# A change to a kernel

A Trainium2 kernel in raw Bass. Each change is traced through the code before it is run; then its result is given, and at the end why.

## The inputs

From the reference program:

~~~python
kernel_name = 'mk_prb_d1_jaxref_r8_59ca1d'
~~~

The reference program's inputs, by name, type and shape:

~~~text
L0_attn_x: float32 [4, 1024, 128]
L0_attn_Wq: float32 [128, 128]
L0_attn_bq: float32 [128]
L0_attn_Wk: float32 [128, 32]
L0_attn_bk: float32 [32]
L0_attn_Wv: float32 [128, 32]
L0_attn_bv: float32 [32]
L0_attn_Wo: float32 [128, 128]
L0_attn_bo: float32 [128]
L0_attn_g1: float32 [128]
L0_attn_b1: float32 [128]
L0_attn_Wf1: float32 [128, 512]
L0_attn_bf1: float32 [512]
L0_attn_Wf2: float32 [512, 128]
L0_attn_bf2: float32 [128]
L0_attn_g2: float32 [128]
L0_attn_b2: float32 [128]
L0_ffn_wqkv: float32 [2, 128, 1536]
L0_ffn_q_scale: float32 [2, 64]
L0_ffn_k_scale: float32 [2, 64]
L0_ffn_wo: float32 [2, 512, 128]
L0_ffn_ln_g: float32 [2, 128]
L0_ffn_ln_b: float32 [2, 128]
L0_ffn_w1: float32 [2, 128, 682]
L0_ffn_b1: float32 [2, 682]
L0_ffn_w2: float32 [2, 341, 128]
L0_ffn_b2: float32 [2, 128]
~~~

## The kernel

This version passes the check below. Parts that the changes do not touch are left out, as marked.

~~~python
from contextlib import ExitStack
import concourse.bass as bass
from concourse import mybir
F32 = mybir.dt.float32
F32R = mybir.dt.float32r
BF16 = mybir.dt.bfloat16
I32 = mybir.dt.int32
ALU = mybir.AluOpType
ACT = mybir.ActivationFunctionType
AX_X = mybir.AxisListType.X
P = 128
BATCH, T, D = 4, 1024, 128
TILES = T // P
CH = 512
CHUNKS = T // CH
TPC = CH // P
LAYERS = 2
A_KV, A_GRP, A_HD, A_WIN, A_FF = 4, 4, 8, 32, 4
B_H, B_HD, B_WIN = 8, 64, 64
B_QK = 2 * B_H * B_HD // P
# ... lines 21 to 52 left out
def qk_tile(k):
    return (k + 4) % B_QK
# ... lines 55 to 63 left out
def program(nc, x, wa, wo, wf1, wf2, wvr, vec, wb, wob, w1, w2, tabs, ident, center, ones, sum_heads, cbf, out):
    ctx = ExitStack()
    with ctx:
        def sb(name, shape, dt=F32):
            return ctx.enter_context(nc.sbuf_tensor(name, shape, dt))
        def sem(name):
            return ctx.enter_context(nc.semaphore(name))
# ... lines 71 to 83 left out
        ones_s = sb("ones_s", [P, P])
        sum_s = sb("sum_s", [P, 2, 32])
        eps_s = sb("eps_s", [P, 1])
        inv_norm = sb("inv_norm", [P, CHUNKS, TPC, 4, 4])
        CB = cbf.shape[1]
        cbf_s = sb("cbf_s", [P, CB], BF16)
        o = 0
        identb = cbf_s[:, 0:128]
        o = 128
        amask, o = [cbf_s[:, o:o + 512], cbf_s[:, o + 512:o + 1024]], o + 1024
        wmask, o = [cbf_s[:, o:o + 512], cbf_s[:, o + 512:o + 1024]], o + 1024
        seln = cbf_s[0:24, o:o + 512]
        o += 512
        assert o == CB
        xn_tok = sb("xn_tok", [P, TILES, D])
        xn_stat = sb("xn_stat", [P, TILES, 2])
        xT = sb("xT", [P, T + 1])
        aT = sb("aT", [P, T])
        hTz = sb("hTz", [P, A_WIN + T])
        hT = hTz[:, A_WIN:]
        with (nc.sbuf_tensor("qZ", [P, T // A_WIN, A_GRP, A_WIN], F32) as qZ, nc.sbuf_tensor("kD", [P, T], F32) as kD,
              nc.sbuf_tensor("O_sb", [P, 2, A_W, A_KV, A_HD], F32) as O_sb,
              nc.sbuf_tensor("OT", [P, TILES, P], F32) as OT, nc.sbuf_tensor("H_sb", [P, 2, CH], F32) as H_sb):
            pass
        qk = sb("qk", [P, B_QK, T])
        vB = sb("vB", [P, TILES, B_H * B_HD])
        vS = sb("vS", [P, TILES, B_H * B_HD])
        vbd = vS[:, 4:8, :].rearrange("p a (w g e) -> p (a w) g e", g=A_KV, e=2 * A_E)
        x_tok = vS[:, 2:4, :].rearrange("p a (t d) -> p (a t) d", d=D)
        hA = sb("hA", [P, T])
        oT = sb("oT", [P, 4, T])
        with nc.sbuf_tensor("a_prob", [P, 4, CH], F32) as a_prob, nc.sbuf_tensor("a_probT", [P, 4, CH], F32) as a_probT:
            pass
        with nc.sbuf_tensor("prob", [P, 2, 2, 4, P], F32) as prob, nc.sbuf_tensor("probT", [P, 2, 2, 4, P], F32) as probT:
            pass
        raw = sb("raw", [P, 4, CH])
        rot = sb("rot", [P, 4, CH])
        sq = sb("sq", [P, 4, CH])
        pc = sb("pc", [P, 2, CH])
        ps_ = sb("ps_", [P, 2, CH])
        pm = vS[:, TILES - 2:TILES, :]
        ss = vS[:, TILES - 2:TILES, :]
        rT = sb("rT", [24, 2, CH], BF16)
        a_rec = sb("a_rec", [P, A_KV, A_W])
        gel = pm
        stat = sb("stat", [P, TILES, 6])
        mv = sb("mv", [P, TILES, 2])
        nw = sb("nw", [P, 4, 64])
        rsp = sb("rsp", [P, 2, TPC, 24], BF16)
        a_max = sb("a_max", [P, 4, A_W])
        negb = sb("negb", [P, 2, 2, 4])
        sumb = sb("sumb", [P, 2, 2, 4])
        recb = sb("recb", [P, 2, 2, 4])
        bank = ctx.enter_context(nc.psum_tensor("bank", [P, 8, 512], F32))
        s_bank = [bank[:, 0:2, :], bank[:, 2:4, :]]
        turn_bank, head_bank = (bank[:, 4, :], bank[:, 5, :]), (bank[:, 6, :], bank[:, 7, :])
        early = bank[:, 6, :]
        tab_a_in = sem("rotation_tables_a_loaded")
        tab_b_in = sem("rotation_tables_b_loaded")
        late_in = sem("later_weights_loaded")
        s_load = sem("weights_loaded")
        first_x = sem("first_x_loaded")
        setup_v = sem("setup_vector")
        setup_p = sem("setup_pool")
        setup_mm = sem("setup_products")
        setup_link = sem("setup_step")
        first = s_load.num
        x_in = sem("x_loaded")
        next_in = sem("next_x_loaded")
        v_shifted = sem("values_shifted")
        win_scored = sem("window_scores_ready")
        win_max = sem("window_maxima_ready")
        win_exp = sem("window_probs_ready")
        win_rec = sem("window_sums_inverted")
        win_norm = [sem("window_probs_scaled_vector"), sem("window_probs_scaled_pool")]
        win_turned = sem("window_probs_turned")
        win_laid = [sem("turned_probs_copied_vector"), sem("turned_probs_copied_scalar")]
        win_heads = sem("window_heads_ready")
        tok_norm = sem("tokens_normed")
        mm_full = sem("product_ready")
        drained = [sem(f"bank{b}_drained") for b in range(RING)]
        raw_rdy = sem("raw_copied")
        prod_rdy = sem("rotary_products")
        sum_rdy = sem("rotated")
        ss_done = sem("squares_summed")
        sums_copied = sem("sums_of_squares_copied")
        side_full = sem("norms_spread_aside")
        side_free = sem("keys_scaled_aside")
        sums_turned = sem("sums_of_squares_turned")
        rot_rdy = [sem(f"rows_exchanged{s}") for s in range(4)]
        rsp_rdy = sem("norms_split")
        rt_full = sem("norms_turned")
        rt_rdy = sem("norms_copied")
        shift_rdy = sem("shifted")
        on_rdy = sem("heads_copied")
        q_apart = [sem("query_heads_apart_scalar"), sem("query_heads_apart_vector")]
        a_val = sem("group_values_ready")
        a_vlaid = sem("group_values_copied")
        a_scored = sem("group_scores_ready")
        a_less = sem("group_scores_less_maxima")
        a_exp = sem("group_probs_ready")
        a_turned = sem("group_probs_turned")
        a_laid = sem("turned_group_probs_copied")
        a_heads = sem("group_heads_ready")
        a_zero = sem("group_values_zeroed")
        a_ones = sem("group_ones_set")
        a_rows = sem("group_heads_copied")
        a_token = sem("group_heads_by_token")
        a_even = sem("group_heads_normalised")
        a_back = sem("group_heads_turned")
        a_kept = sem("turned_group_heads_copied")
        rstd_rdy = sem("rstd_ready")
        hn_rdy = sem("ln_ready")
        fin_rdy = sem("branches_added")
        out_rdy = sem("out_ready")
        out_done = sem("out_stored")
        early_sum = sem("first_head_sum_ready")
        early_added = sem("first_head_sum_added")
        early_cen = sem("first_centred_ready")
        early_copied = sem("first_centred_copied")
        early_mean = sem("first_variance_ready")
        early_log = sem("first_variance_log")
        v_link = sem("vector_step")
        last = v_link.num
        def xc(c):
            return xT[:, 1 + c * CH:1 + (c + 1) * CH]
        def cc(c):
            return slice(c * CH, (c + 1) * CH)
        biases = [(wa_s[:, at:at + P], V_B1, dst) for at, dst in ((WA_Q, V_BQ), (WA_QR, V_BQR), (WA_K, V_BK), (WA_KR, V_BKR))]
        biases += [(wf1_s[:, f * P:(f + 1) * P], V_B2, V_BF1 + f) for f in range(4)]
        for l in range(LAYERS):
            for half in range(2):
                for f, (s, w) in enumerate(HID_T):
                    biases.append((w1_s[:, l, half * HID + s:half * HID + s + w], V_L + l * VL_N + VL_B,
                                   V_L + l * VL_N + VL_B1 + half * 3 + f))
        NB = len(biases)
        wvr_s = aT[:, 0:P]
        def tokens(dram, b):
            return dram[bass.ds(b, 1), :, :].rearrange("a (t p) d -> p (a t) d", p=P)
# ... lines 223 to 240 left out
        def token_moments(dve, link):
            for t in range(TILES):
                ins = dve.bn_stats(stat[:, t, :], xn_tok[:, t, :])
            link(ins)
            for t in range(TILES):
                ins = dve.bn_aggr(mv[:, t, :], stat[:, t, :])
            link(ins)
            inv_root(dve, link, mv[:, :, 1], EPS, ALU.add, TILES)
        def norm_tokens(dve, link):
            token_moments(dve, link)
            for t in range(TILES):
# ... lines 252 to 254 left out
        def keep_moments(dve, link):
            token_moments(dve, link)
            dve.tensor_copy(xn_stat[:, :, 0], mv[:, :, 0])
            link(dve.tensor_copy(xn_stat[:, :, 1], nw[:, 1, 0:TILES]))
        with nc.Block() as block:
            @block.sync
            def _(sp):
                sp.dma_start(xn_tok[:, :, :], tokens(x, 0)).then_inc(first_x, 16)
                for dst, src in ((wa_s[:, :], wa), (vec_s[:, :], vec), (wo_s[:, :, :], wo), (wf1_s[:, :], wf1),
                                 (wvr_s, wvr), (w1_s[:, :, :], w1)):
                    sp.dma_start(dst, src).then_inc(s_load, 16)
                sp.dma_start(tab_s[:, 4:6, :], tabs[:, 4:6, :]).then_inc(tab_a_in, 16)
                sp.dma_start(wb_s[:, :, :], wb).then_inc(late_in, 16)
                sp.dma_start(tab_s[:, 0:4, :], tabs[:, 0:4, :]).then_inc(tab_b_in, 16)
# ... lines 269 to 276 left out
            def _(pool):
                pool.memset(vS[0:64, 0, :], 0.0).then_inc(setup_p, 1)
# ... lines 279 to 285 left out
                    pe.matmul(bank[0:w.shape[1], 0, n:n + 1], w, vec_s[:, b:b + 1], start=True, stop=True)
                pe.matmul(bank[:, 0, NB:NB + 1], wvr_s, vec_s[:, V_B1:V_B1 + 1],
                          start=True, stop=True).then_inc(setup_mm, 1)
                pe.wait_ge(setup_v, 1)
                for j in range(A_GRP):
                    mm = pe.matmul(bank[:, 1, 0:1], wo_s[:, j, :], bias[:, V_BVR:V_BVR + 1],
                                   start=(j == 0), stop=(j == A_GRP - 1))
                mm.then_inc(setup_mm, 1)
            @block.vector
            def _(dve):
                dve.wait_ge(first_x, 16)
                link = linker(dve, setup_link)
                norm_tokens(dve, link)
                keep_moments(dve, link)
                dve.wait_ge(s_load, 16 * 11)
                dve.wait_ge(setup_mm, 1)
                dve.tensor_tensor(bias[:, V_BVR:V_BVR + 1], bank[:, 0, NB:NB + 1], vec_s[:, V_BVR:V_BVR + 1],
                                  ALU.add).then_inc(setup_v, 1)
                for n, (w, _, dst) in enumerate(biases):
                    m = w.shape[1]
                    dve.tensor_tensor(bias[0:m, dst:dst + 1], bank[0:m, 0, n:n + 1], vec_s[0:m, dst:dst + 1],
                                      ALU.add).then_inc(setup_v, 1)
                dve.tensor_scalar(wa_s[:, :], wa_s[:, :], vec_s[:, V_G1:V_G1 + 1], None, ALU.mult).then_inc(setup_v, 1)
                dve.tensor_scalar(wf1_s[:, :], wf1_s[:, :], vec_s[:, V_G2:V_G2 + 1], None,
                                  ALU.mult).then_inc(setup_v, 1)
                for l in range(LAYERS):
                    g = V_L + l * VL_N + VL_G
                    dve.tensor_scalar(w1_s[:, l, :], w1_s[:, l, :], vec_s[:, g:g + 1], None,
                                      ALU.mult).then_inc(setup_v, 1)
                dve.wait_ge(setup_mm, 2)
                dve.tensor_tensor(bias[:, V_BO:V_BO + 1], bank[:, 1, 0:1], vec_s[:, V_BO:V_BO + 1],
                                  ALU.add).then_inc(setup_v, 1)
        def pair(br, c, k):
            return c * 2 + k if br < 0 else 4 + br * 16 + c * 8 + k
        def taken(eng, i):
            eng.wait_ge(drained[i % RING], i // RING + 1)
        def use_wait(eng, i):
            if i >= RING:
                eng.wait_ge(drained[i % RING], i // RING)
        h_tok = oT[:, 0, :].rearrange("p (t d) -> p t d", d=D)
        def ln_n(name, c):
            return {"a_ln": 0, "ln0": 1, "ln1": 2}[name] * CHUNKS + c
        def values_use(br, t):
            return USE0[f"v{br}{t // TPC}"] + t % TPC
        RAW0 = {0: 2, 1: 2 + 16}
        def on(l, t):
            return l * TILES + t
        def apart_at(c, j):
            return qZ[:, c * CH // A_WIN:(c + 1) * CH // A_WIN, j, :]
        def query_norm(t):
            return inv_norm[:, t // TPC, t % TPC, :, 2:4]
        def wide(ap):
            return ap.unsqueeze(2).to_broadcast([P, 4, P])
        with nc.Fori(0, BATCH) as b:
            with nc.Block() as block:
                out_b = tokens(out, b)
                @block.sync
                def _(sp):
                    sp.wait_ge(tok_norm, TILES)
                    sp.wait_ge(mm_full, 4)
                    sp.dma_start(xn_tok[:, :, :], tokens(x, b + 1)).then_inc(next_in, 16)
                    for jb in range(LAYERS * CHUNKS * B_QK):
                        l, slot = jb // (CHUNKS * B_QK), jb % 4
                        sp.wait_ge(raw_rdy, RAW0[l] + jb % (CHUNKS * B_QK) + 1)
                        if jb >= 4:
# ... lines 351 to 366 stand in the diff
                        sp.wait_ge(out_rdy, c + 1)
                        sp.dma_start(out_b[:, c * TPC:(c + 1) * TPC, :],
                                     x_tok[:, c * TPC:(c + 1) * TPC, :]).then_inc(out_done, 16)
                    sp.wait_ge(out_done, 16 * CHUNKS)
                @block.gpsimd
                def _(pool):
                    pool.memset(vbd[:, :, :, :], 0.0).then_inc(a_zero, 1)
                    pool.wait_ge(a_zero, 1)
                    for half in range(2):
                        pool.memset(vbd[64 * half:64 * half + 64, :, :, A_E * half + A_HD:A_E * half + A_HD + 1],
                                    1.0).then_inc(a_ones, 1)
                        pool.wait_ge(a_ones, half + 1)
                    for br in (-1, 0, 1):
                        for c in range(CHUNKS):
                            for k in range(2 if br < 0 else B_QK):
                                j = pair(br, c, k)
                                if br < 0:
                                    taken(pool, USE0["a_proj"] + c * 4 + 2 * k)
                                    taken(pool, USE0["a_proj"] + c * 4 + 2 * k + 1)
                                    dst = sq[:, c, :] if k else kD[:, cc(c)]
                                else:
                                    continue
                                pool.tensor_tensor(dst, pc[:, j % 2, :], ps_[:, j % 2, :],
                                                   ALU.add).then_inc(sum_rdy, 1)
                        for t in range(TILES if br >= 0 else 0):
                            n = on(br, t)
                            pool.wait_ge(win_rec, n + 1)
                            p = prob[:, t % 2, 1, :, :]
                            pool.tensor_tensor(p, p, wide(recb[:, t % 2, 1, :]), ALU.mult).then_inc(win_norm[1], 1)
                @block.tensor
                def _(pe):
                    def product(i, parts, signal=True):
                        use_wait(pe, i)
                        m = parts[0][0].shape[1]
                        n = parts[0][1].shape[1]
                        for q, (lhs, rhs) in enumerate(parts):
                            mm = pe.matmul(bank[0:m, i % RING, 0:n], lhs, rhs, start=(q == 0),
                                           stop=(q == len(parts) - 1))
                        mm.then_inc(mm_full, 1)
                    def group_scores(n, pieces):
                        if n == 0:
                            pe.wait_ge(sum_rdy, pair(-1, CHUNKS - 1, 0) + 1)
                            for i in range(USE0["a_wo"] - RING, USE0["a_wo"]):
                                taken(pe, i)
                        else:
                            if n >= 4:
                                pe.wait_ge(a_less, n + pieces - 4)
                        c = n // A_KV // 2
                        pe.wait_ge(q_apart[0], c + 1)
                        pe.wait_ge(q_apart[1], c + 1)
                        for m in range(n, n + pieces):
                            pe.matmul(bank[:, m % 4, :], identb, amask[m < A_KV], start=True, stop=False,
                                      skip_group_check=True)
                        for w in range(A_W):
                            for m in range(n, n + pieces):
                                g = m % A_KV
                                r = slice(32 * g, 32 * g + 32)
                                q0 = (m // A_KV * A_W + w) * A_WIN
                                k0 = max(q0 - A_WIN, 0)
                                n0 = (w + 1) * 2 * A_WIN - (q0 + A_WIN - k0)
                                mm = pe.matmul(bank[:, m % 4, n0:(w + 1) * 2 * A_WIN], qZ[r, q0 // A_WIN, :, :].rearrange("p j q -> p (j q)"),
                                               kD[r, k0:q0 + A_WIN], start=False, stop=(w == A_W - 1),
                                               skip_group_check=True)
                        mm.then_inc(a_scored, 1)
                    def group_turn(n):
# ... lines 432 to 461 left out
                                              O_sb[:, quarter % 2, 4 * t:4 * t + 4, :, :].rearrange("p w g d -> p (w g d)"),
                                              ident_s[:, :])
                        mm.then_inc(a_back, 1)
                    def attention():
                        group_scores(0, 2)
                        for n in range(A_PIECES + 8):
                            if n % 2 == 0 and n + 2 < A_PIECES:
                                group_scores(n + 2, 2)
                            if 4 <= n < A_PIECES + 4:
                                group_weigh(n - 4)
                            if 2 <= n < A_PIECES + 2:
                                group_turn(n - 2)
                            if n >= 8 and n % 4 == 0:
                                group_tokens((n - 8) // 4)
                            if n >= 11 and n % 4 == 3:
                                group_back((n - 11) // 4)
                    def group_out():
                        u = USE0["a_wo"]
                        pe.wait_ge(a_kept, A_QUARTERS)
                        pe.wait_ge(a_less, A_PIECES)
                        for j in range(A_GRP):
                            for w in range(4):
                                r = slice(32 * w, 32 * w + 32)
                                mm = pe.matmul(bank[:, (u + w) % RING, 0:TILES * A_WIN], wo_s[r, j, :],
                                               OT[r, :, j * A_WIN:(j + 1) * A_WIN], start=(j == 0),
                                               stop=(j == A_GRP - 1), skip_group_check=True)
                                if j == A_GRP - 1:
                                    mm.then_inc(mm_full, 1)
                    def window_scores(l, t):
                        if t >= 2:
                            pe.wait_ge(win_exp, 2 * on(l, t - 1))
                        elif t == 0:
                            for i in range(USE0[f"wo{l}"] - RING, USE0[f"wo{l}"]):
                                taken(pe, i)
                            for k in range(4):
                                pe.wait_ge(sum_rdy, pair(l, 0, k) + 1)
                            taken(pe, norm_use(l, 0, 3))
                            pe.wait_ge(sum_rdy, pair(l, 1, B_QK - 1) + 1)
                        if t == TPC:
                            pe.wait_ge(side_free, l * 4 + 4)
                        dst = s_bank[t % 2]
                        for g in range(2):
                            pe.matmul(dst[:, g, :], identb, wmask[t == 0], start=True, stop=False,
                                      skip_group_check=True)
                        for h in range(4):
                            for half in range(2):
                                q0 = t * P + 64 * half
                                w = min(q0, B_WIN) + 64
                                for g in range(2):
                                    r = slice(64 * g, 64 * g + 64)
                                    mm = pe.matmul(dst[64 * half:64 * half + 64, g, (h + 1) * P - w:(h + 1) * P],
                                                   qk[r, h, q0:q0 + 64], qk[r, 4 + h, q0 + 64 - w:q0 + 64],
                                                   start=False, stop=(h == 3), skip_group_check=True)
                        mm.then_inc(win_scored, 1)
                    def window_turn(l, t):
                        for g in range(2):
                            pe.wait_ge(win_norm[g], on(l, t) + 1)
                            if on(l, t):
                                pe.wait_ge(win_laid[g], on(l, t))
                            if t == 0:
                                pe.wait_ge(side_free, l * 4 + 4)
                            for h in range(4):
                                mm = pe.transpose(turn_bank[g][:, h * P:(h + 1) * P], prob[:, t % 2, g, h, :],
                                                  ident_s[:, :])
                            mm.then_inc(win_turned, 1)
                    def window_weigh(l, t):
                        for g in range(2):
                            pe.wait_ge(win_laid[g], on(l, t) + 1)
                        taken(pe, values_use(l, t))
                        pe.wait_ge(v_shifted, 32 * (l * CHUNKS + t // TPC + 1))
                        if on(l, t):
                            pe.wait_ge(on_rdy, on(l, t))
                        for h in range(4):
                            for half in range(2):
                                for g in range(2):
                                    v = (vB if half else vS)[:, t, (2 * h + g) * B_HD:(2 * h + g + 1) * B_HD]
                                    mm = pe.matmul(head_bank[1][64 * g:64 * g + 64,
                                                                    h * P + 64 * half:h * P + 64 * half + 64],
                                                   v, probT[:, t % 2, g, h, 64 * half:64 * half + 64],
                                                   start=True, stop=True, skip_group_check=True)
                        mm.then_inc(win_heads, 1)
                    def window_attention(l):
                        for t in range(TILES):
                            if 1 < t + 1 < TILES:
                                window_scores(l, t + 1)
                            if t >= 2:
                                window_weigh(l, t - 2)
                            if t >= 1:
                                window_turn(l, t - 1)
                            if t == 6:
                                pe.wait_ge(on_rdy, on(l, TPC))
                                for f in range(4):
                                    mm = pe.matmul(early, wob_s[:, l, f, :], oT[:, f, cc(0)], start=(f == 0),
                                                   stop=(f == 3))
                                mm.then_inc(early_sum, 1)
                            if t == 7:
                                pe.wait_ge(shift_rdy, l * 4 + 3)
                                pe.matmul(early, center_s[:, :], hT[:, cc(0)], start=True, stop=True)\
                                  .then_inc(early_cen, 1)
                        window_weigh(l, TILES - 2)
                        window_turn(l, TILES - 1)
                        window_weigh(l, TILES - 1)
                        pe.wait_ge(early_copied, l + 1)
                        pe.matmul(early, ones_s[:, 0:P], sq[:, 0, :], start=True, stop=True).then_inc(early_mean, 1)
                    def layernorm(name, src, ready):
                        for c in range(CHUNKS):
                            ready(c)
                            product(USE0[name] + c, [(center_s[:, :], src(c))])
                    def ln_mean(name):
                        for c in range(CHUNKS):
                            taken(pe, USE0[name] + c)
                            product(USE0[f"{name}_mean"] + c,
                                    [(ones_s[:, 0:P], (oT[:, 1, cc(c)] if name == "a_ln" else sq[:, c, :]))])
                    def a_hidden(c, half):
                        pe.wait_ge(hn_rdy, c + 1)
                        for q in range(2):
                            f = 2 * half + q
                            product(USE0[f"a_hid{c}{half}"] + q, [(wf1_s[:, f * P:(f + 1) * P], hA[:, cc(c)])])
                    def a_output(c):
                        for half in range(2):
                            for q in range(2):
                                taken(pe, USE0[f"a_hid{c}{half}"] + q)
                        product(USE0[f"a_out{c}"], [(wf2_s[:, f, :], oT[:, f, cc(c)]) for f in range(4)])
                    for c in range(CHUNKS):
                        for w in range(2):
                            i = USE0["in"] + 2 * c + w
                            use_wait(pe, i)
                            if w:
                                pe.wait_ge(tok_norm, (c + 1) * TPC)
                            for tt in range(TPC):
                                t = c * TPC + tt
                                tok = (xn_tok if w == 0 else h_tok)[:, t, :]
                                mm = pe.transpose(bank[:, i % RING, tt * P:(tt + 1) * P], tok, ident_s[:, :])
                            mm.then_inc(mm_full, 1)
                    u = USE0["a_proj"]
                    for c in range(CHUNKS):
                        taken(pe, USE0["in"] + 2 * c + 1)
                        for k, (w0, w1_) in enumerate(((WA_K, WA_KR), (WA_Q, WA_QR))):
                            product(u + c * 4 + 2 * k, [(wa_s[:, w0:w0 + P], hT[:, cc(c)])])
# ... lines 601 to 610 left out
                    layernorm("a_ln", lambda c: aT[:, cc(c)],
                              lambda c: [taken(pe, USE0["a_wo"] + w) for w in range(4)])
                    pe.wait_ge(late_in, 16 * 4)
                    for l in range(LAYERS):
                        def sum_squares(c, part):
                            for m in range(4):
                                k = 4 * part + m
                                taken(pe, qk_use(l, c, k))
# ... lines 619 to 621 left out
                        def turn_sums(c):
                            pe.wait_ge(sums_copied, l * CHUNKS + c + 1)
                            for tt in range(TPC):
# ... lines 625 to 627 left out
                        def turn_norms(c):
                            pe.wait_ge(rsp_rdy, l * CHUNKS + c + 1)
                            for tt in range(TPC):
# ... lines 631 to 633 left out
                        def spread_norms(c, tiles):
                            pe.wait_ge(rt_rdy, l * CHUNKS + c + 1)
                            for k in tiles:
                                product(norm_use(l, c, k), [(seln[:, k * P:(k + 1) * P], rT[:, c, :])])
                        def spread_aside():
                            pe.wait_ge(rt_rdy, l * CHUNKS + 2)
# ... lines 640 to 644 left out
                        for c in range(CHUNKS):
                            pe.wait_ge(shift_rdy, l * 4 + c + 1)
                            for k in range(B_QK):
# ... lines 648 to 658 left out
                            for tt in range(TPC):
                                t = c * TPC + tt
# ... lines 661 to 670 left out
                        pe.wait_ge(on_rdy, on(l, TILES))
# ... lines 672 to 676 left out
                        taken(pe, USE0[f"ln{l}"])
                        product(USE0[f"ln{l}_mean"], [(ones_s[:, 0:P], sq[:, 1, :])])
                        a_output(l)
                        def mlp_hidden(c, tiles):
                            pe.wait_ge(hn_rdy, (l + 1) * CHUNKS + c + 1)
# ... lines 682 to 686 left out
                        def mlp_output(c):
                            for f in range(3):
                                taken(pe, ffn_use(l, c, 2 * f))
# ... lines 690 to 701 left out
                    for c in range(CHUNKS):
# ... lines 703 to 705 left out
                        for tt in range(TPC):
                            t = c * TPC + tt
# ... lines 708 to 711 left out
                def _(act):
# ... lines 713 to 739 left out
                    def copy_norms(l, c):
                        act.wait_ge(rt_full, l * CHUNKS + c + 1)
                        act.activation(rT[:, c, :], bank[0:24, 6 + c, 0:256].bitcast(BF16), ACT.Copy).then_inc(rt_rdy, 1)
                    def window_probs(l, t):
                        act.wait_ge(win_max, on(l, t) + 1)
                        if on(l, t) >= 2:
                            act.wait_ge(win_turned, 2 * (on(l, t) - 1))
# ... lines 747 to 757 left out
                    def window_lay(l, t):
                        act.wait_ge(win_turned, 2 * on(l, t) + 2)
                        if on(l, t) >= 2:
                            act.wait_ge(win_heads, on(l, t) - 1)
                        act.activation(probT[:, t % 2, 1, :, :], turn_bank[1].rearrange("p (h q) -> p h q", h=4),
                                       ACT.Copy).then_inc(win_laid[1], 1)
                    def window_out(l, t):
                        act.wait_ge(win_heads, on(l, t) + 1)
                        act.activation(oT[:, :, t * P:(t + 1) * P],
                                       head_bank[1].rearrange("p (f q) -> p f q", f=4), ACT.Copy).then_inc(on_rdy, 1)
                    def window_attention(l):
                        copy_norms(l, 1)
                        for t in range(TILES):
# ... lines 771 to 775 left out
                        window_out(l, TILES - 2)
                        window_lay(l, TILES - 1)
# ... lines 778 to 780 left out
                        window_out(l, TILES - 1)
# ... lines 782 to 785 left out
                    def layernorm(name):
                        for c in range(CHUNKS):
# ... lines 788 to 792 left out
                    def ln_root(name):
                        u = USE0[f"{name}_mean"]
                        for c in range(CHUNKS):
                            act.wait_ge(mm_full, u + c + 1)
                            act.activation(ln_buffers(name, c)[2], bank[:, (u + c) % RING, :], ACT.Ln,
                                           bias=eps_s[:, 0:1]).then_inc(drained[(u + c) % RING], 1)
                        for c in range(CHUNKS):
                            taken(act, u + c)
                            _, _, log, root = ln_buffers(name, c)
                            act.activation(root, log, ACT.Exp, scale=-0.5).then_inc(rstd_rdy, 1)
                    def a_hidden(c, half):
                        for q in range(2):
                            i, f = USE0[f"a_hid{c}{half}"] + q, 2 * half + q
                            act.wait_ge(mm_full, i + 1)
                            act.activation(oT[:, f, cc(c)], bank[:, i % RING, :], ACT.Gelu,
                                           bias=bias[:, V_BF1 + f:V_BF1 + f + 1]).then_inc(drained[i % RING], 1)
                    for c in range(CHUNKS):
                        for w in range(2):
                            i = USE0["in"] + 2 * c + w
                            act.wait_ge(mm_full, i + 1)
                            act.activation(xc(c) if w == 0 else hT[:, cc(c)], bank[:, i % RING, :], ACT.Copy)\
                               .then_inc(drained[i % RING], 1)
                    def apart(c):
                        act.wait_ge(sum_rdy, pair(-1, c, 1) + 1)
                        for j in range(2):
                            ins = act.activation(apart_at(c, j), sq[:, c, :].rearrange("p (w q) -> p w q", q=A_WIN), ACT.Identity,
                                                 scale=vec_s[:, V_BLK + j:V_BLK + j + 1])
                        ins.then_inc(q_apart[0], 1)
                    apart(0)
                    act.wait_ge(a_val, 1)
                    act.wait_ge(a_zero, 1)
                    for half in range(2):
                        r = slice(64 * half, 64 * half + 64)
                        act.activation(vbd[r, :, :, A_E * half:A_E * half + A_HD],
                                       head_bank[0][r, :].rearrange("p (w g d) -> p w g d", g=A_KV, d=A_HD),
                                       ACT.Copy).then_inc(a_vlaid, 1)
                    apart(1)
                    attention()
                    layernorm("a_ln")
                    for l in range(LAYERS):
                        for c in range(CHUNKS):
                            for k in range(B_QK):
                                i, j = qk_use(l, c, k), pair(l, c, k)
                                jb = j - 4
                                act.wait_ge(mm_full, i + 1)
                                if jb >= 4:
                                    act.wait_ge(prod_rdy, jb - 3)
                                g = V_L + l * VL_N + VL_QS + qk_tile(k) // 4
                                act.activation(raw[:, jb % 4, :], bank[:, i % RING, :], ACT.Identity,
                                               scale=vec_s[:, g:g + 1]).then_inc(raw_rdy, 1)
                                if jb >= 4:
                                    act.wait_ge(ss_done, jb // 4)
                                act.activation(sq[:, jb % 4, :], bank[:, i % RING, :], ACT.Square)\
                                   .then_inc(drained[i % RING], 1)
                                if c and k == 3:
                                    copy_norms(l, 0)
                            if l == 0 and c == 0:
                                ln_root("a_ln")
                            for tt in range(TPC):
                                i, t = USE0[f"v{l}{c}"] + tt, c * TPC + tt
                                if tt == 0:
                                    act.wait_ge(ss_done, (l * CHUNKS + c + 1) * 2)
                                    act.activation(ss[:, c, :], bank[:, 4 + c, :], ACT.Copy)\
                                       .then_inc(sums_copied, 1)
                                act.wait_ge(mm_full, i + 1)
                                if l:
# ... lines 859 to 864 stand in the diff
                        act.wait_ge(mm_full, i + 1)
                        act.activation(sq[:, 3, :], bank[:, i % RING, :], ACT.Copy)
                        act.activation(sq[:, 1, :], bank[:, i % RING, :], ACT.Square).then_inc(drained[i % RING], 1)
                        a_hidden(l, 1)
                        i = USE0[f"ln{l}_mean"]
                        act.wait_ge(early_mean, l + 1)
                        act.activation(pc[:, 0, :], early, ACT.Ln, bias=eps_s[:, 0:1]).then_inc(early_log, 1)
                        act.wait_ge(mm_full, i + 1)
                        act.activation(pc[:, 1, :], bank[:, i % RING, :], ACT.Ln,
                                       bias=eps_s[:, 0:1]).then_inc(drained[i % RING], 1)
                        act.wait_ge(early_log, l + 1)
                        act.activation(ps_[:, 0, :], pc[:, 0, :], ACT.Exp, scale=-0.5).then_inc(rstd_rdy, 1)
                        taken(act, i)
                        act.activation(ps_[:, 1, :], pc[:, 1, :], ACT.Exp, scale=-0.5).then_inc(rstd_rdy, 1)
                        for c in range(CHUNKS):
                            for f, (s, w) in enumerate(HID_T):
                                i = ffn_use(l, c, 2 * f + 1)
                                n = (l * CHUNKS + c) * 3 + f
                                act.wait_ge(mm_full, i + 1)
                                before = c * 3 + f - 2
                                if before >= 0:
                                    taken(act, ffn_use(l, before // 3, 2 * (before % 3)))
                                bc = V_L + l * VL_N + VL_B1 + 3 + f
                                act.activation(gel[0:w, n % 2, :], bank[0:w, i % RING, :], ACT.Gelu,
                                               bias=bias[0:w, bc:bc + 1]).then_inc(drained[i % RING], 1)
                @block.vector
                def _(dve):
                    link = linker(dve, v_link)
                    def rotated(l, c, k):
                        if k < 0:
                            c, k = c - 1, k + B_QK
                        j = pair(l, c, k)
                        if j == 4:
                            dve.wait_ge(mm_full, USE0["a_wo"] + 4)
                        elif c == 0 and k == 0:
                            dve.wait_ge(win_scored, on(l, 0))
                        dve.wait_ge(prod_rdy, j - 4 + 1)
                        dve.tensor_tensor(qk[:, qk_tile(k), cc(c)], pc[:, j % 2, :], ps_[:, j % 2, :],
                                          ALU.add).then_inc(sum_rdy, 1)
                    def rotate(br, c, k, i, ct, st):
                        j = pair(br, c, k)
                        A = br < 0
                        if j >= 2:
                            dve.wait_ge(sum_rdy, j - 1)
                        if A:
                            bq, bqr = (V_BQ, V_BQR) if k else (V_BK, V_BKR)
                            dve.wait_ge(mm_full, i + 1)
                            dve.scalar_tensor_tensor(pc[:, j % 2, :], bank[:, i % RING, :], bias[:, bq:bq + 1], ct,
                                                     ALU.add, ALU.mult).then_inc(drained[i % RING], 1)
                            dve.wait_ge(mm_full, i + 2)
                            dve.scalar_tensor_tensor(ps_[:, j % 2, :], bank[:, (i + 1) % RING, :],
                                                     bias[:, bqr:bqr + 1], st, ALU.add, ALU.mult)\
                               .then_inc(drained[(i + 1) % RING], 1)
                        else:
                            jb = j - 4
                            dve.wait_ge(raw_rdy, RAW0[br] + c * 8 + k + 1)
                            dve.tensor_tensor(pc[:, j % 2, :], raw[:, jb % 4, :], ct, ALU.mult)
                            if c or k:
                                rotated(br, c, k - 1)
                            dve.wait_ge(rot_rdy[jb % 4], 32 * (jb // 4 + 1))
                            dve.tensor_tensor(ps_[:, j % 2, :], rot[:, jb % 4, :], st, ALU.mult).then_inc(prod_rdy, 1)
                    def attention():
                        def maximum(n, pieces):
                            if n % pieces == 0:
                                dve.wait_ge(a_scored, n // pieces + 1)
# ... lines 930 to 954 left out
                    def window_maxima(l, t):
                        dve.wait_ge(win_scored, on(l, t) + 1)
                        if on(l, t) >= 2:
                            dve.wait_ge(win_exp, 2 * (on(l, t) - 1))
# ... lines 959 to 962 left out
                    def window_lay(l, t):
                        dve.wait_ge(win_turned, 2 * on(l, t) + 1)
                        if on(l, t) >= 2:
                            dve.wait_ge(win_heads, on(l, t) - 1)
                        dve.tensor_copy(probT[:, t % 2, 0, :, :], turn_bank[0].rearrange("p (h q) -> p h q", h=4))\
                           .then_inc(win_laid[0], 1)
                    def window_scale(l, t):
                        n = on(l, t)
# ... lines 971 to 979 left out
                    def window_attention(l):
                        for t in range(TILES):
                            if 1 < t + 1 < TILES:
# ... lines 983 to 991 left out
                        window_lay(l, TILES - 1)
                    def layernorm(name):
                        for c in range(CHUNKS):
# ... lines 995 to 1005 left out
                    for t in range(TILES):
# ... lines 1007 to 1022 left out
                    for c in range(CHUNKS):
                        shift(c)
                    for w in range(4):
# ... lines 1026 to 1029 left out
                        dve.scalar_tensor_tensor(dst, bank[:, i % RING, 0:TILES * A_WIN].rearrange("p (t q) -> p t q", t=TILES),
# ... lines 1031 to 1033 left out
                    for l in range(LAYERS):
                        vl = V_L + l * VL_N
                        def norms(c):
                            dve.wait_ge(sums_turned, l * CHUNKS + c + 1)
# ... lines 1038 to 1041 left out
                            r_ = nw[:, 2, 0:32].rearrange("p (t k e) -> p t k e", t=TPC, k=4)
# ... lines 1043 to 1055 left out
                        for c in range(CHUNKS):
                            for k in range(B_QK):
# ... lines 1058 to 1065 left out
                        rotated(l, 1, B_QK - 1)
# ... lines 1067 to 1078 left out
                        taken(dve, i)
# ... lines 1080 to 1090 left out
                        def gated(c, tiles):
                            for f in tiles:
                                w = HID_T[f][1]
                                i = ffn_use(l, c, 2 * f)
                                n = (l * CHUNKS + c) * 3 + f
                                dve.wait_ge(mm_full, i + 1)
                                taken(dve, i + 1)
# ... lines 1098 to 1101 left out
                        def mlp_sum(c):
# ... lines 1103 to 1107 left out
                            taken(dve, i)
# ... lines 1109 to 1118 left out
                    for c in range(CHUNKS):
                        i = USE0["out"] + c
                        dve.wait_ge(mm_full, i + 1)
                        tt = slice(c * TPC, (c + 1) * TPC)
# ... lines 1123 to 1242 left out
~~~

## The check

Each version is built for the chip and then run in the instruction-level simulator with its race detector on. The run must end, and the outputs must be finite and agree with the reference within bounds. A version can fail by a data race, a semaphore race, a deadlock, NaN or inf, wrong values, a read of memory that it has not written, or a refusal by the build. The simulator fills memory that was never written with NaN and refuses most reads of bytes that still belong to an earlier tile. The race detector takes semaphore waits and drains, with what follows from them, as order. Queue order serves between TensorE's matmuls and transposes, except in the row-tile case below; on another engine it does not order a compute instruction's write after an earlier compute instruction's read, whatever the distance. It also counts as data races, when nothing orders them, two engines on one PSUM bank and 32-partition quadrant, reads included; two matmuls from different row tiles of one tiling mode into one bank and quadrant; and two Pool instructions in which different Q7 cores both read or both write the same 16 partitions, the cores being counted from each operand's start partition. A wait on an engine's compute instruction covers its earlier compute instructions. Most reads of SBUF or PSUM bytes last written under another tensor's name are refused, padding included.

## Change 1, to the kernel above

~~~diff
--- before.py
+++ after.py
@@ -351,16 +351,6 @@
                             sp.wait_ge(prod_rdy, jb - 3)
                         for r in range(2):
                             sp.dma_start(rot[r::2, slot, :], raw[1 - r::2, slot, :]).then_inc(rot_rdy[slot], 16)
-                        if jb % B_QK == B_QK - 1:
-                            c = jb // B_QK % CHUNKS
-                            for t in range(c * TPC, (c + 1) * TPC):
-                                taken(sp, values_use(l, t))
-                            if l:
-                                sp.wait_ge(win_heads, on(l, 0))
-                            t0, t1 = c * TPC, (c + 1) * TPC
-                            sp.dma_start(vS[64:128, t0:t1, :], vB[0:64, t0:t1, :]).then_inc(v_shifted, 16)
-                            u1 = min(t1, TILES - 1)
-                            sp.dma_start(vS[0:64, t0 + 1:u1 + 1, :], vB[64:128, t0:u1, :]).then_inc(v_shifted, 16)
                     sp.wait_ge(win_heads, LAYERS * TILES)
                     sp.dma_start(x_tok[:, :, :], tokens(x, b)).then_inc(x_in, 16)
                     for c in range(CHUNKS):
@@ -859,6 +849,12 @@
                                     act.wait_ge(win_heads, on(l, 0))
                                 act.activation(vB[:, t, :], bank[:, i % RING, :], ACT.Copy)\
                                    .then_inc(drained[i % RING], 1)
+                            t0, t1 = c * TPC, (c + 1) * TPC
+                            for t in range(t0, t1):
+                                taken(act, values_use(l, t))
+                            act.dma_start(vS[64:128, t0:t1, :], vB[0:64, t0:t1, :]).then_inc(v_shifted, 16)
+                            u1 = min(t1, TILES - 1)
+                            act.dma_start(vS[0:64, t0 + 1:u1 + 1, :], vB[64:128, t0:u1, :]).then_inc(v_shifted, 16)
                         window_attention(l)
                         a_hidden(l, 0)
                         i = USE0[f"ln{l}"]
~~~

### Trace

1. Hunks, in order.
 - SP hunk: removes, at `jb % B_QK == B_QK - 1`, four `taken(sp, values_use(l, t))`, the `win_heads` wait for l=1, and two vB→vS DMAs that each add 16 to `v_shifted`. The rot DMAs stay.
 - ACT hunk: adds, after the tt loop of each (l, c), four `taken(act, ...)` and the same two DMAs.

2. Shapes. For c=0: t0,t1 = 0,4, so writes are vS[64:128, 0:4] and, with u1=4, vS[0:64, 1:5]. For c=1: vS[64:128, 4:8] and, with u1=7, vS[0:64, 5:8] from vB[64:128, 4:7]. The source spans 3 tiles and so does the destination. The four writes of a layer are disjoint. Tile 0 low keeps the setup zeros, as before. All are SBUF to SBUF with one dtype, and the Trainium skill's DMA page lets ACT issue plain DMAs (HWDGE).

3. Does the DMA read vB before the copies land? ACT queue order alone would not show it. Each copy `act.activation(vB[:, t, :], ...)` does `.then_inc(drained[i % RING], 1)`, and `taken` waits `drained[i % RING] >= i // RING + 1` for all four tiles. The waits stand in front of the DMAs, so the data has landed.

4. Is the lost `if l: sp.wait_ge(win_heads, on(l, 0))` replaced? For l=1, on(1,0)=8. ACT executes `act.wait_ge(win_heads, on(l, 0))` inside the tt loop before each copy, hence before the new DMAs. All eight `window_weigh` of layer 0 have then read vS and vB. For l=0 neither version has the wait. The replacement is complete.

5. Aliases of vS. `ss` and `gel` are tiles 6 and 7. At c=0 the DMAs reach tile 4 only. At c=1 they overwrite both `ss` rows. ACT's own `ss[:, c, :]` write precedes the copies, and a wait on the later `drained` covers it. The PE reads of `ss` in `turn_sums` lie among left-out lines; the `mm_full`→copy→`drained` chain to the DMA is the same one SP had. Pool's zeros and ones in `vbd`, and ACT's `a_vlaid` writes, precede branch A's PE work and the value products. DVE reads of layer 0's `gel` precede layer 1 through the MLP sum, although that code is partly left out.

6. Did SP's other waits carry an order ACT lacks? SP held `raw_rdy` up to its jb and `prod_rdy >= jb-3`; at jb=7 that is 4, at 15 it is 12, at 31 it is 28. ACT wrote `raw` itself and has `act.wait_ge(prod_rdy, jb - 3)` at the same jb. Nothing is lost there.

7. Later accesses once ordered by the SP queue: `sp.dma_start(x_tok...)` writes vS tiles 2 and 3. It waits `win_heads` for 16. PE's `window_weigh` waits `v_shifted, 32 * (l * CHUNKS + t // TPC + 1)`: 32 and 64 in layer 0, 96 and 128 in layer 1. Reaching 16 heads therefore implies all eight shift DMAs landed. Layer 1's copies over vB are held by `win_heads` 8, after PE saw 64.

8. Can chunk 1's increments meet PE's wait for 32 while chunk 0 is unfinished? Within a layer no wait on `v_shifted` separates the pairs, in either version. The skill warns that two in-flight DMAs sharing a semaphore can do this on silicon, and does not call one queue's completions FIFO. In the old code the rot DMAs and `prod_rdy` between the pairs also give no wait on `v_shifted`; they prove the first pair landed only if completions on the queue are ordered. That same ordering would serve two pairs on the ACT queue. The gap between pairs still spans eight projections. The concern is inherited rather than introduced, but remains the weakest point.
 Between layers, `win_heads` 8 requires 64 first, so the pairs separate cleanly.

9. Deadlock? The added waits are on increments ACT has already issued. PE's value products were awaited with `mm_full`. PE's wait of 32 for tile 0 comes in window attention, after both chunks' values; ACT issues both pairs before its own `window_attention(l)`. SP simply runs ahead to the next rot waits. No cycle forms.

10. Iteration end: the last pair is covered by PE's wait for 128, so no increment straggles into a semaphore reset, and `v_shifted` has one issuing engine throughout.

11. Forecast: the riskiest new access is the ACT-issued vB read with its overwrite of the `ss` tiles; `taken(act, values_use(l, t))` closes it. The shared `v_shifted` count leaves a small residue of doubt. The version should pass.

Verdict before the run: it passes the check (chance of passing: 83 in 100).

### Result

The version failed with a semaphore race.

~~~text
SemaphoreRace: PE (I-1176) waits for semaphore $111 values_shifted >= 32, which can be met by Activation (I-2395) (incremented it to 16), Activation (I-2396) (incremented it to 32) and also by Activation (I-2453) (incremented it to 48), Activation (I-2454) (incremented it to 64): on hardware the wait may pass after either.
~~~

## Trying a fix

PE's wait for `values_shifted >= 32` counts Activation I-2395 and I-2396, layer 0's chunk 0 pair (to 16, 32). I-2453 and I-2454 (to 48, 64) are its chunk 1 pair. Step 8 raised this and dismissed it as inherited. On SP, later `rot` DMAs over the same engines followed the first pair; their strongly ordered increments land after its own, and `rot_rdy`, DVE, `prod_rdy` carried that back to SP before the second pair. The added `act.dma_start` lines leave no such DMA between the ACT pairs, and `taken` shows only that copies finished. While PE's wait stays at 32 on this shared semaphore, the second pair must follow either PE's wait or the first pair's increments. PE reaches that wait only after both chunks, so ACT should await the earlier pair's full count.

~~~diff
--- before.py
+++ after.py
@@ -853,4 +853,6 @@
                             for t in range(t0, t1):
                                 taken(act, values_use(l, t))
+                            if l or c:
+                                act.wait_ge(v_shifted, 32 * (l * CHUNKS + c))
                             act.dma_start(vS[64:128, t0:t1, :], vB[0:64, t0:t1, :]).then_inc(v_shifted, 16)
                             u1 = min(t1, TILES - 1)
~~~

ACT now waits for 32, 64 and 96 before its second, third and fourth pairs, so each pair's increments follow all those PE's lower wait counts. The awaited DMAs were already issued by ACT and depend on nothing later, so no cycle arises, and PE's last wait for 128 stays. The remaining risk is a second fault hidden in the left-out reads of `ss` or `gel`; the `drained` waits before the copies match SP's, which makes that unlikely. Chance of passing: 92 in 100.

The patched version passed the check.

The check found no second fault; no chip ran it. The waits cure the fault. Pair 1 can no longer be in flight with pair 0, and ACT's later work waits too; the wait for 64 repeats what `win_heads` 8 implied. The forecast puts the `drained` waits "before the copies"; `taken(act, values_use(l, t))` follows the vB copies. That PE waits "only after both chunks" rests partly on left-out lines.

## Why change 1 failed

Where a `>=` wait counts DMA increments, as here, an increment that it did not count is harmless only when it is ordered after the wait or after the counted increments. That is a settled rule of the check. The Trainium skill's DMA page gives the chip's reason: in-flight DMAs sharing a semaphore can satisfy a wait while data is stale. Before the change, the wait for `prod_rdy` 12 at jb=15 covered `rot` DMAs queued behind layer 0's first pair, and so kept the second pair's increments after the first's. A chip could be harmed, though the timing was not run.

The trace in hindsight. Step 8 met the fault and closed it wrongly. It said "That same ordering would serve two pairs on the ACT queue" and called the concern "inherited rather than introduced". It took bare issue order on ACT for as good as a proof by completion of later DMAs on SP's queue, and ACT issues no DMA between its pairs.

Step 6 erred likewise with "Nothing is lost there": ACT's `prod_rdy` wait has the same value, but the rot DMAs it covers are on SP's queue, where the pairs no longer are.

To carry over. When DMAs that share one semaphore move to another queue, trace what proved the earlier one complete before the later was issued, including waits on other DMAs queued after it, and check that the new queue keeps that proof or has another order that puts the later increments after the wait or after the counted ones.
